# A change to a kernel

A Trainium2 kernel in raw Bass for eight cores. Each change is traced through the code before it is run; then its result is given, and at the end why.

## The inputs

From the reference program:

~~~python
kernel_name = 'mk_conv_preact_d4_conv_nhwc256_r4_4f69e1'
~~~

The reference program's inputs, by name, type and shape, before any split over the cores:

~~~text
x: float32 [2, 64, 64, 64]
L0_conv_kernel: float32 [3, 3, 2, 32, 64]
L0_conv_bias: float32 [64]
L1_conv_W: float32 [64, 64]
L2_conv_W: float32 [64, 64]
L3_conv_W_in: float32 [256, 64]
L3_conv_conv_w: float32 [128, 1, 4]
L3_conv_conv_b: float32 [128]
L3_conv_W_out: float32 [64, 128]
~~~

## The kernel

This version passes the check below. Parts that the changes do not touch are left out, as marked.

~~~python
from contextlib import ExitStack
import concourse.bass as bass
from concourse import mybir
F32 = mybir.dt.float32
F16 = mybir.dt.float16
U32 = mybir.dt.uint32
ALU = mybir.AluOpType
ACT = mybir.ActivationFunctionType
CORES = 8
B, IMG, C = 2, 64, 64
SHARES = CORES // B
T = IMG * IMG
HALVES = 2
HC = HALVES * C
HT = T // HALVES
HROWS = IMG // HALVES
QT = T // SHARES
SEAMS = SHARES
CTX = C // 2
LAYERS = 2
BANK = 512
CHUNKS = HT // BANK
TILES = T // 128
HTILES = HT // 128
DI = 128
TAPS = 4
GN_EPS = 1e-5
SIM_EPS = 1e-12
XN_SCALE = 256.0
P_SCALE = 2.0 ** 14
RELU_SCALE = P_SCALE ** 0.5 / XN_SCALE ** 2
T_SCALE = 16.0
EXPONENT = 0x7F800000
STEP_TILES = 4
STEPS = TILES // STEP_TILES
GROUPS = T // BANK
LSTEPS = GROUPS * STEPS
PCOLS = STEP_TILES * BANK
AHEAD = 4
R_SLOTS, P_SLOTS, H_SLOTS = 4, 4, 4
PAIRS = (0, 2, 6)
LAST_WHOLE = 4
FIRST_DVE_SQUARES = (0, 1, 3)
VALUE_STEPS = (2, 4)
def is_whole(step):
    return step < STEPS or step % (STEPS // HALVES) == STEPS // HALVES - 1 or step >= LSTEPS - LAST_WHOLE
def squared_by_dve(step):
    group, p = divmod(step, STEPS)
    if group == 0:
        return step in FIRST_DVE_SQUARES + (STEPS - 1,)
    return is_whole(step) and step < LSTEPS - LAST_WHOLE and (p == STEPS - 1 or group % 2 == 1)
def steps_done(kind, layer, step, others=False):
    return sum((kind(i) != others) * (layer + (i <= step)) for i in range(LSTEPS))
NORMED = (3, 2, 0, 1)
VALUES_ORDER = (3, 2, 0, 1)
SQUARED_BY_ACT = (slice(0, BANK), slice(BANK, 2 * BANK), slice(2 * BANK, 2 * BANK + BANK // 2))
SQUARED_BY_DVE = (slice(3 * BANK, HT), slice(2 * BANK + BANK // 2, 3 * BANK))
LOW_AHEAD_OF_POOL = 2
SPREAD_BANKS = (4, 5)
VBATCH = 4
VALUE_BATCHES = HTILES // VBATCH
ROWS = BANK // IMG
LEAD = TAPS
STRIP_ROWS = HROWS + 2
TAP_ROWS = {0: 0, 2: CTX, 1: 2 * CTX}
CENTRE_ROW = 3 * CTX
NORM_PACK = 4
LAST_ROW = (HTILES // NORM_PACK - 1) * HALVES
CONST_WIDTHS = (128, HC, 128, LAST_ROW + 32, SEAMS)
START_WARM = 13
WARM_PRODUCTS = ((0, 8), (10, 3), (6, 8), (10, 12))
OWN = 4
PIECE = QT // OWN
def half_of(h):
    return slice(h * C, (h + 1) * C)
def chunk(n):
    return slice(n * BANK, (n + 1) * BANK)
def own_piece(n):
    return slice(n * PIECE, (n + 1) * PIECE)
def strip_part(n):
    return 0 if n == 0 else n * ROWS + 2, (n + 1) * ROWS + 2
STRIP_INNER = slice(1, IMG - 1)
STRIP_EDGES = (
    (slice(TAP_ROWS[0], TAP_ROWS[0] + CTX), slice(IMG - 1, IMG)),
    (slice(TAP_ROWS[2], TAP_ROWS[2] + CTX), slice(0, 1)),
    (slice(TAP_ROWS[1], CENTRE_ROW + CTX), slice(0, IMG, IMG - 1)),
)
class Chain:
    def __init__(self, eng, sem):
        self.eng, self.sem, self.n = eng, sem, 0
    def link(self, ins):
        self.n += 1
        ins.then_inc(self.sem, 1)
        self.eng.wait_ge(self.sem, self.n)
def build(nc, x, x_strips, constants, conv_k, conv_b, w1, w2, w_in, dw_w, dw_b, w_out, out):
    with ExitStack() as ctx:
        def sb(name, shape, dt=F32):
            return ctx.enter_context(nc.sbuf_tensor(name, shape, dt))
        def sem(name):
            return ctx.enter_context(nc.semaphore(name))
        X = sb("X", [HC, HT])
        Xn = sb("Xn", [HC, HT])
        Hn, Hsq = sb("Hn", [HC, HT]), sb("Hsq", [HC, HT])
        XS = sb("XS", [128, T], F16)
        XR = sb("XR", [128, T], F16)
        TS = sb("TS", [128, HALVES, HTILES, 2 * C], F16)
# ... lines 107 to 118 left out
        y_unscale = sb("y_unscale", [HC, LAYERS])
        w_in_nat = sb("w_in_nat", [DI, 2, C])
        w_out_nat = sb("w_out_nat", [C, DI])
        dw = sb("dw", [DI, TAPS])
        dw_bias = sb("dw_bias", [DI, 1])
        w_taps_nat = sb("w_taps_nat", [DI, TAPS, C])
        w_taps = sb("w_taps", [128, 2, DI])
        gate_abs = sb("gate_abs", [DI, C])
        gate_max = sb("gate_max", [DI, 1])
        gate_pow = sb("gate_pow", [DI, 1])
        gate_inv = sb("gate_inv", [DI, 1])
        gate_unscale = sb("gate_unscale", [DI, 1])
        gate_nat = sb("gate_nat", [DI, C])
        gate_t = sb("gate_t", [C, DI])
        gate_hi = sb("gate_hi", [2 * C, DI], F16)
        gate_lo = sb("gate_lo", [2 * C, DI], F16)
        w_outT = sb("w_outT", [DI, C])
        bn = sb("bn", [HC, CHUNKS, 6])
        mv = sb("mv", [HC, 2])
        gmean = sb("gmean", [HC, 1])
        dev2 = sb("dev2", [HC, 1])
        eps, unread = sb("eps", [HC, 1]), sb("unread", [HC, 1])
        gvar = sb("gvar", [HC, 1])
        gstd = sb("gstd", [HC, 1])
        rstd0 = sb("rstd0", [HC, 1])
        newton = sb("newton", [HC, 1])
        rhalf = sb("rhalf", [HC, 1])
        mhalf = sb("mhalf", [HC, 1])
        rstd = sb("rstd", [HC, 1])
        nshift = sb("nshift", [HC, 1])
        row_of = sb("row_of", [128, HTILES, HC])
        n2, nrm, nrt, inv = (sb(n, [128, 128]) for n in ("n2", "nrm", "nrt", "inv"))
        TW = sb("TW", [128, HALVES, HTILES, C])
        Rr = [sb(f"R{i}", [128, PCOLS])[:] for i in range(R_SLOTS)]
        Pp = [sb(f"P{i}", [128, PCOLS])[:] for i in range(P_SLOTS)]
# ... lines 154 to 158 left out
        before = sb("before", [HC, TAPS - 1])
# ... lines 160 to 163 left out
        PS = ctx.enter_context(nc.psum_tensor("PS", [128, 8, BANK], F32))
        def value_sums(v):
            return PS[:, v, :].rearrange("p (k h d) -> p h k d", h=HALVES, d=C)
# ... lines 167 to 172 left out
        dve_step, epi_step = sem("dve_step"), sem("epi_step")
        wsq_ready, wnorm_ready, wstd_in, wstd_ready, wscaled_ready = (
            sem(n) for n in ("wsq_ready", "wnorm_ready", "wstd_in", "wstd_ready", "wscaled_ready"))
        wgate_ready, gate_lo_ready = sem("wgate_ready"), sem("gate_lo_ready")
        wtaps_ready, wtapsT_ready, w_last_ready = sem("wtaps_ready"), sem("wtapsT_ready"), sem("w_last_ready")
        stats_ready, gmean_ready, dev2_ready, gvar_ready, std_ready, norm_ready = (
            sem(n) for n in ("stats_ready", "gmean_ready", "dev2_ready", "gvar_ready", "std_ready", "norm_ready"))
        strip_dve_ready, strip_act_ready, conv_ready, x_updated = (
            sem(n) for n in ("strip_dve_ready", "strip_act_ready", "conv_ready", "x_updated"))
        h_ready, hsq_ready, hsq_dve_ready, n2_ready, n2max_ready, nrm_ready, inv_ready = (
            sem(n) for n in ("h_ready", "hsq_ready", "hsq_dve_ready", "n2_ready", "n2max_ready", "nrm_ready", "inv_ready"))
        bc_ready, xn_ready = sem("bc_ready"), sem("xn_ready")
        hi_ready = [sem(f"hi{h}_ready") for h in range(HALVES)]
        lo_ready = [sem(f"lo{h}_ready") for h in range(HALVES)]
        first_hi_crossed, first_lo_crossed = sem("first_hi_crossed"), sem("first_lo_crossed")
        keys_moved = [sem(f"keys{i}_moved") for i in range(CHUNKS)]
        queries_moved = [None] + [sem(f"queries{i}_moved") for i in range(1, GROUPS)]
        t_ready, thi_ready, tlo_ready = sem("t_ready"), sem("thi_ready"), sem("tlo_ready")
        s_ready, relu_done, sq_done, whole_ready, ph_done, pl_ready, pv_done, y_used, tw_ready = (
            sem(n) for n in ("s_ready", "relu_done", "sq_done", "whole_ready", "ph_done", "pl_ready", "pv_done", "y_used",
                             "tw_ready"))
        def wait_squared(eng, layer, step):
            if squared_by_dve(step):
                eng.wait_ge(whole_ready, steps_done(squared_by_dve, layer, step))
            else:
                eng.wait_ge(sq_done, steps_done(squared_by_dve, layer, step, others=True))
        def wait_split(eng, layer, step):
            eng.wait_ge(pl_ready, steps_done(is_whole, layer, step, others=True))
        def wait_weights_used(eng, layer, step):
            if is_whole(step):
                eng.wait_ge(pv_done, layer * LSTEPS + step + 1)
            else:
                wait_split(eng, layer, step)
        before_normed, before_ready, seq_first_ready, seq_second_ready, h_hi_ready, h_lo_ready = (
# ... lines 207 to 210 left out
        ZEROS = 5
        CONV_LOADS = 7
        block = ctx.enter_context(nc.Block())
        @block.sync
        def _(sp):
            for n in range(CHUNKS):
                sp.dma_start(X[:, chunk(n)], x[n]).then_inc(x_loaded[n], 16)
            sp.dma_start(consts[:], constants).then_inc(consts_loaded, 16)
            for n in range(CHUNKS):
                first, end = strip_part(n)
                sp.dma_start(strips[:, :, first:end, :], x_strips[:, :, first:end, :]).then_inc(strip_loaded[n], 16)
                if n == 0:
                    for kx in (0, 2):
# ... lines 224 to 229 left out
                    for h in range(HALVES):
                        sp.dma_start(conv_bias[half_of(h), :], conv_b.rearrange("(f o) -> f o", o=1)).then_inc(
                            conv_w_loaded, 16)
                if n == 1:
                    for l, w in enumerate((w1, w2)):
                        for h in range(HALVES):
                            sp.dma_start(w_diag[half_of(h), l, half_of(h)], w).then_inc(sim_w_loaded, 16)
            sp.dma_start(w_in_nat[:], w_in.rearrange("(s d) c -> d s c", s=2)).then_inc(ssm_w_loaded, 16)
            sp.dma_start(dw[:], dw_w.rearrange("d o k -> d (o k)")).then_inc(ssm_w_loaded, 16)
            sp.dma_start(dw_bias[:], dw_b.rearrange("(d o) -> d o", o=1)).then_inc(ssm_w_loaded, 16)
            sp.dma_start(w_out_nat[:], w_out).then_inc(ssm_w_loaded, 16)
            for layer in range(LAYERS):
                for i in range(CHUNKS):
                    own, cols = chunk(i), chunk(CHUNKS + i)
                    sp.wait_ge(hi_ready[1], layer * CHUNKS + i + 1)
                    sp.dma_start(XS[0:C, cols], XR[C:HC, cols]).then_inc(keys_moved[i], 16)
                    if i >= 1:
                        sp.wait_ge(lo_ready[0], layer * CHUNKS + i + 1)
                        sp.dma_start(XR[C:HC, own], XS[0:C, own]).then_inc(queries_moved[i], 16)
                        sp.dma_start(XR[0:C, own], XS[C:HC, own]).then_inc(queries_moved[i], 16)
                    sp.wait_ge(lo_ready[1], layer * CHUNKS + i + 1)
                    sp.dma_start(XR[0:C, cols], XS[C:HC, cols]).then_inc(queries_moved[CHUNKS + i], 16)
            for n in range(OWN):
                sp.wait_ge(x_final, n + 1)
# ... lines 254 to 256 left out
        def _(pool):
# ... lines 258 to 268 left out
            for side, ky in enumerate((0, 2)):
                for k in range(SEAMS):
                    nc.gpsimd.tensor_tensor(conv_seam[:, side, k, :], conv_w[:, ky, :],
                                            mask[:, k:k + 1].to_broadcast([128, C]), ALU.mult).then_inc(seam_w_ready, 1)
            pool.wait_ge(sim_w_loaded, 16 * LAYERS * HALVES)
            nc.gpsimd.tensor_tensor(w_sq[:], w_diag[:], w_diag[:], ALU.mult).then_inc(wsq_ready, 1)
            rows = half_of(1)
            for layer in range(LAYERS):
# ... lines 277 to 295 left out
        def _(act):
            def group_std(done):
                act.wait_ge(gmean_ready, done)
                nc.scalar.activation(dev2[:], PS[:, 6, 0:1], ACT.Square, bias=mv[:, 0:1], scale=-1.0).then_inc(dev2_ready, 1)
                act.wait_ge(gvar_ready, done)
                nc.scalar.activation(gstd[:], PS[:, 4, 0:1], ACT.Sqrt, bias=eps[:]).then_inc(std_ready, 1)
# ... lines 302 to 305 left out
            for n in range(CHUNKS):
                act.wait_ge(strip_loaded[n], 16)
                first, end = strip_part(n)
                part = strip[1][:, first:end, STRIP_INNER]
                nc.scalar.activation(part, part, ACT.Identity, bias=nshift[:], scale=rstd[:]).then_inc(strip_act_ready, 1)
            act.wait_ge(wstd_in, 1)
            nc.scalar.activation(w_pow[:], w_pow[:], ACT.Sqrt).then_inc(wstd_ready, 1)
            for layer in range(LAYERS):
# ... lines 314 to 325 left out
                for n, v in enumerate(VALUES_ORDER):
# ... lines 327 to 329 left out
                    act.wait_ge(t_ready, layer * VALUE_BATCHES + n + 1)
                    nc.scalar.activation(TW[:, :, v * VBATCH:(v + 1) * VBATCH, :], value_sums(v), ACT.Copy).then_inc(
                        tw_ready, 1)
                def high_part(i):
                    act.wait_ge(xn_ready, layer * CHUNKS + i + 1)
                    cols = chunk(i)
                    nc.scalar.activation(XS[0:C, cols], Xn[0:C, cols], ACT.Copy).then_inc(hi_ready[0], 1)
                    if i == 0:
                        nc.scalar.activation(XR[C:HC, cols], Xn[0:C, cols], ACT.Copy).then_inc(first_hi_crossed, 1)
                def relu(step, parts=range(2)):
                    at = layer * LSTEPS + step
                    if at >= R_SLOTS:
                        wait_squared(act, *divmod(at - R_SLOTS, LSTEPS))
                    for e in parts:
                        bank = PAIRS[(step * 2 + e) % len(PAIRS)]
                        act.wait_ge(s_ready, at * 2 + e + 1)
                        nc.scalar.activation(Rr[step % R_SLOTS][:, e * 2 * BANK:(e + 1) * 2 * BANK],
                                             PS[:, bank:bank + 2, :].rearrange("p z n -> p (z n)"),
                                             ACT.Relu, scale=RELU_SCALE).then_inc(relu_done, 1)
                def square(step):
                    at = layer * LSTEPS + step
                    act.wait_ge(relu_done, at * 2 + 2)
                    if at >= P_SLOTS:
                        wait_weights_used(act, *divmod(at - P_SLOTS, LSTEPS))
                    nc.scalar.activation(Pp[step % P_SLOTS], Rr[step % R_SLOTS], ACT.Square).then_inc(sq_done, 1)
                for i in range(CHUNKS - 1):
                    high_part(i)
# ... lines 357 to 373 left out
                nc.scalar.activation(Su[n], PS[:, n, 0:PIECE], ACT.Silu, bias=dw_bias[:, 0:1])
                nc.scalar.activation(Sz[n], PS[:, n, PIECE:2 * PIECE], ACT.Silu, scale=gate_unscale[:, 0:1]).then_inc(
                    silu_done, 1)
        @block.vector
        def _(dve):
            link = Chain(dve, dve_step).link
            for h in range(HALVES):
                nc.vector.memset(w_diag[half_of(h), :, half_of(1 - h)], 0.0).then_inc(zeros_ready, 1)
            nc.vector.memset(conv_w[TAP_ROWS[1]:TAP_ROWS[1] + CTX, 1, :], 0.0).then_inc(zeros_ready, 1)
            nc.vector.memset(conv_w[CENTRE_ROW:, 0:3:2, :], 0.0).then_inc(zeros_ready, 1)
            nc.vector.memset(eps[:], GN_EPS).then_inc(zeros_ready, 1)
            for n in range(CHUNKS):
                dve.wait_ge(x_loaded[n], 16)
                ins = nc.vector.bn_stats(bn[:, n, :], X[:, chunk(n)])
            link(ins)
            def group_norm(done, mean_column=0):
                nc.vector.bn_aggr(mv[:], bn[:].rearrange("p n s -> p (n s)")).then_inc(stats_ready, 1)
                dve.wait_ge(dev2_ready, done)
                nc.vector.tensor_copy(gmean[:], PS[:, 6, mean_column:mean_column + 1])
                dve.wait_ge(std_ready, done)
                nc.vector.reciprocal(rstd0[:], gstd[:])
                link(nc.vector.tensor_scalar(gvar[:], PS[:, 4, 0:1], GN_EPS, None, ALU.add))
                nc.vector.scalar_tensor_tensor(out=newton[:], in0=rstd0[:], scalar=rstd0[:, 0:1], in1=gvar[:],
                                               op0=ALU.mult, op1=ALU.mult)
                nc.vector.tensor_scalar(rhalf[:], rstd0[:], -0.5, None, ALU.mult)
                link(nc.vector.scalar_tensor_tensor(out=mhalf[:], in0=gmean[:], scalar=0.5, in1=rstd0[:],
                                                    op0=ALU.mult, op1=ALU.mult))
                nc.vector.scalar_tensor_tensor(out=rstd[:], in0=newton[:], scalar=-3.0, in1=rhalf[:],
                                               op0=ALU.add, op1=ALU.mult)
                nc.vector.scalar_tensor_tensor(out=nshift[:], in0=newton[:], scalar=-3.0, in1=mhalf[:],
                                               op0=ALU.add, op1=ALU.mult).then_inc(norm_ready, 1)
            def normalised(out_, in_, rows):
                return nc.vector.tensor_scalar(out_, in_, gmean[rows, 0:1], rstd[rows, 0:1], ALU.subtract, ALU.mult)
            group_norm(1, mean_column=1)
            dve.wait_ge(norm_ready, 1)
            for n in range(CHUNKS):
                dve.wait_ge(strip_loaded[n], 16)
                first, end = strip_part(n)
                part = strip[0][:, first:end, STRIP_INNER]
                normalised(part, part, slice(0, HC))
                for rows, edge in STRIP_EDGES:
                    part = strips[rows, :, first:end, edge]
                    ins = normalised(part, part, rows)
                ins.then_inc(strip_dve_ready, 1)
            def scale_value_weights():
                flat = "p l n -> p (l n)"
                dve.wait_ge(wnorm_ready, 1)
                nc.vector.tensor_scalar(w_pow[:].rearrange(flat), PS[:, 4, 0:LAYERS * HC], 1e-30, None,
                                        ALU.max).then_inc(wstd_in, 1)
                dve.wait_ge(wstd_ready, 1)
                bits = w_pow[:].rearrange(flat).bitcast(U32)
                link(nc.vector.tensor_scalar(bits, bits, EXPONENT, None, ALU.bitwise_and))
                mirrored = w_sq[:].rearrange(flat).bitcast(U32)
                link(nc.vector.tensor_scalar(mirrored, bits, EXPONENT, None, ALU.bitwise_xor))
                nc.vector.scalar_tensor_tensor(out=w_scaled[:], in0=w_diag[:], scalar=T_SCALE / 2, in1=w_sq[:],
                                               op0=ALU.mult, op1=ALU.mult).then_inc(wscaled_ready, 1)
            def output_scales():
                dve.wait_ge(wscaled_ready, 1)
                for l in range(LAYERS):
                    ins = nc.vector.scalar_tensor_tensor(out=w_sq[:, l, :], in0=w_pow[:, l, :],
                                                         scalar=1.0 / (T_SCALE * P_SCALE), in1=ident,
                                                         op0=ALU.mult, op1=ALU.mult)
                link(ins)
                link(nc.vector.tensor_reduce(out=y_unscale[:], in_=w_sq[:], axis=mybir.AxisListType.X, op=ALU.add))
            def last_weights():
                dve.wait_ge(ssm_w_loaded, 16 * 4)
                for i in range(TAPS):
                    ins = nc.vector.tensor_scalar(w_taps_nat[:, i, :], w_in_nat[:, 0, :], dw[:, TAPS - 1 - i:TAPS - i], None,
                                                  ALU.mult)
                ins.then_inc(wtaps_ready, 1)
                gate = w_in_nat[:, 1, :]
                link(nc.vector.scalar_tensor_tensor(out=gate_abs[:], in0=gate, scalar=-1.0, in1=gate, op0=ALU.mult,
# ... lines 446 to 451 left out
                nc.vector.tensor_scalar(gate_unscale[:], gate_pow[:], 1.0 / (T_SCALE * XN_SCALE), None, ALU.mult)
                nc.vector.tensor_scalar(gate_nat[:], gate, gate_inv[:, 0:1], T_SCALE, ALU.mult, ALU.mult).then_inc(
                    wgate_ready, 1)
            def split_gate():
                dve.wait_ge(w_last_ready, 1)
                for half in (half_of(0), half_of(1)):
                    nc.vector.tensor_tensor(gate_lo[half, :], gate_t[:], gate_hi[0:C, :], ALU.subtract).then_inc(
                        gate_lo_ready, 1)
            dve.wait_ge(conv_w_loaded, 16 * CONV_LOADS)
            for n in range(CHUNKS):
                dve.wait_ge(conv_ready, n + 1)
                nc.vector.scalar_tensor_tensor(out=X[:, chunk(n)], in0=PS[:, n, :], scalar=conv_bias[:, 0:1],
                                               in1=X[:, chunk(n)], op0=ALU.add, op1=ALU.add).then_inc(x_updated, 1)
                dve.wait_ge(x_updated, n + 1)
                ins = nc.vector.bn_stats(bn[:, n, :], X[:, chunk(n)])
                if n == 0:
                    scale_value_weights()
            link(ins)
            for layer in range(LAYERS):
                group_norm(layer + 2)
                dve.wait_ge(norm_ready, layer + 2)
                for n, i in enumerate(NORMED):
                    if n == CHUNKS - 1:
                        dve.wait_ge(n2_ready, layer + 1)
                        nc.vector.tensor_scalar(n2[:], PS[:, 7, 0:128], SIM_EPS, None, ALU.max).then_inc(n2max_ready, 1)
                    normalised(Hn[:, chunk(i)], X[:, chunk(i)], slice(0, HC)).then_inc(h_ready, 1)
                    if n < len(SQUARED_BY_DVE):
                        cols = SQUARED_BY_DVE[n]
                        dve.wait_ge(h_ready, layer * len(NORMED) + n + 1)
                        nc.vector.tensor_tensor(Hsq[:, cols], Hn[:, cols], Hn[:, cols], ALU.mult).then_inc(hsq_dve_ready, 1)
                dve.wait_ge(nrm_ready, layer + 1)
                link(nc.vector.reciprocal(nrm[:], nrm[:]))
                link(nc.vector.scalar_tensor_tensor(out=nrt[:], in0=nrm[:], scalar=-0.5 * XN_SCALE, in1=nrm[:],
                                                    op0=ALU.mult, op1=ALU.mult))
                link(nc.vector.tensor_tensor(nrt[:], nrt[:], n2[:], ALU.mult))
                nc.vector.scalar_tensor_tensor(out=inv[:], in0=nrt[:], scalar=1.5 * XN_SCALE, in1=nrm[:],
                                               op0=ALU.add, op1=ALU.mult).then_inc(inv_ready, 1)
                def value_parts(half):
                    dve.wait_ge(tw_ready, (layer + 1) * VALUE_BATCHES)
                    nc.vector.tensor_copy(TS[:, half, :, 0:C], TW[:, half]).then_inc(thi_ready, 1)
                    dve.wait_ge(thi_ready, layer * HALVES + half + 1)
                    nc.vector.tensor_tensor(TS[:, half, :, C:2 * C], TW[:, half], TS[:, half, :, 0:C],
                                            ALU.subtract).then_inc(tlo_ready, 1)
                def unit_vectors(i):
                    dve.wait_ge(bc_ready, layer * CHUNKS + i + 1)
                    cols = chunk(i)
                    nc.vector.tensor_tensor(Xn[:, cols], PS[:, SPREAD_BANKS[i % 2], :], Hn[:, cols], ALU.mult).then_inc(
                        xn_ready, 1)
                def low_part(i):
                    rows, cols = half_of(0), chunk(i)
                    dve.wait_ge(hi_ready[0], layer * CHUNKS + i + 1)
                    nc.vector.tensor_tensor(XS[C:HC, cols], Xn[rows, cols], XS[rows, cols], ALU.subtract).then_inc(
                        lo_ready[0], 1)
                    if i == 0:
                        dve.wait_ge(lo_ready[0], layer * CHUNKS + 1)
                        nc.vector.tensor_copy(XR[rows, cols], XS[C:HC, cols]).then_inc(first_lo_crossed, 1)
                unit_vectors(0)
                unit_vectors(1)
# ... lines 510 to 513 left out
                def part_hi(step):
                    at = layer * LSTEPS + step
                    wait_squared(dve, layer, step)
                    if at >= H_SLOTS:
                        dve.wait_ge(pv_done, at - H_SLOTS + 1)
                    nc.vector.tensor_copy(Ph[step % H_SLOTS], Pp[step % P_SLOTS]).then_inc(ph_done, 1)
                def part_lo(step):
                    dve.wait_ge(ph_done, steps_done(is_whole, layer, step, others=True))
                    nc.vector.tensor_tensor(Pl[step % H_SLOTS], Pp[step % P_SLOTS], Ph[step % H_SLOTS],
                                            ALU.subtract).then_inc(pl_ready, 1)
                def whole_square(step):
                    at = layer * LSTEPS + step
                    dve.wait_ge(relu_done, at * 2 + 2)
                    if at >= P_SLOTS:
                        wait_weights_used(dve, *divmod(at - P_SLOTS, LSTEPS))
                    relu = Rr[step % R_SLOTS]
                    nc.vector.tensor_tensor(Pp[step % P_SLOTS], relu, relu, ALU.mult).then_inc(whole_ready, 1)
                def epilogue(group, part):
                    rows, cols = half_of(group // CHUNKS), chunk(group % CHUNKS)
                    at = layer * GROUPS + group
                    if part == 0:
                        dve.wait_ge(pv_done, (at + 1) * STEPS)
                    else:
                        dve.wait_ge(epi_step, at + 1)
                    nc.vector.scalar_tensor_tensor(
                        out=X[rows, cols], in0=PS[part * C:(part + 1) * C, 4 + group % 2, :],
                        scalar=y_unscale[rows, layer:layer + 1], in1=X[rows, cols], op0=ALU.mult,
                        op1=ALU.add).then_inc(y_used if part else epi_step, 1)
                def statistics(n):
                    return nc.vector.bn_stats(bn[:, n, :], X[:, chunk(n)])
                for step in range(LSTEPS - LAST_WHOLE):
                    group, i = divmod(step, STEPS)
                    if squared_by_dve(step):
                        whole_square(step)
                    elif not is_whole(step):
                        part_hi(step)
                        part_lo(step)
                    if (layer, step) == (0, 6):
                        output_scales()
                    if (layer, step) == (0, 3 * STEPS + 1):
                        last_weights()
                    if (layer, step) == (1, 6):
                        split_gate()
                    if step in VALUE_STEPS:
                        value_parts(VALUE_STEPS.index(step))
                    if 1 <= group < GROUPS - 1 and i in (STEPS // 2, STEPS // 2 + 1):
                        epilogue(group - 1, i - STEPS // 2)
                    if CHUNKS < group < GROUPS - 1 and i == STEPS // 2 + 2:
                        dve.wait_ge(y_used, layer * GROUPS + group)
                        statistics(group - 1 - CHUNKS)
                for part in range(2):
                    epilogue(GROUPS - 2, part)
                dve.wait_ge(y_used, layer * GROUPS + GROUPS - 1)
                statistics(CHUNKS - 2)
                for part in range(2):
                    epilogue(GROUPS - 1, part)
                dve.wait_ge(y_used, (layer + 1) * GROUPS)
                link(statistics(CHUNKS - 1))
            group_norm(LAYERS + 2)
            dve.wait_ge(norm_ready, LAYERS + 2)
            own = half_of(0)
            for n in range(OWN):
                at = LEAD - 1 + n * PIECE
                normalised(seq[0:C, at:at + PIECE], X[own, own_piece(n)], own).then_inc(seq_first_ready, 1)
            for n in range(OWN):
                tokens = seq[0:C, LEAD - 1 + n * PIECE:LEAD - 1 + (n + 1) * PIECE]
                dve.wait_ge(seq_first_ready, n + 1)
                nc.vector.tensor_scalar(Hs[0:C, own_piece(n)], tokens, XN_SCALE, None, ALU.mult).then_inc(h_hi_ready, 1)
                dve.wait_ge(h_hi_ready, n + 1)
                nc.vector.scalar_tensor_tensor(out=Hs[C:2 * C, own_piece(n)], in0=tokens, scalar=XN_SCALE,
                                               in1=Hs[0:C, own_piece(n)], op0=ALU.mult, op1=ALU.subtract).then_inc(
                    h_lo_ready, 1)
            def into_image(n):
                dve.wait_ge(o_ready, n + 1)
                nc.vector.tensor_tensor(X[own, own_piece(n)], PS[0:C, 4 + n, 0:PIECE], X[own, own_piece(n)],
                                        ALU.add).then_inc(x_final, 1)
            for n in range(OWN):
                dve.wait_ge(silu_done, n + 1)
                nc.vector.scalar_tensor_tensor(out=Yg[n], in0=Su[n], scalar=4.0, in1=Sz[n],
                                               op0=ALU.mult, op1=ALU.mult).then_inc(gated_ready, 1)
                if n >= 1:
                    into_image(n - 1)
            into_image(OWN - 1)
        @block.tensor
        def _(pe):
            mm = nc.tensor.matmul
            def keep_warm(products):
                for _ in range(products):
                    mm(PS[:, 7, 0:128], ones[:], ones[:], start=True, stop=True)
            def group_means(done, means=quad_mean):
                keep_warm(WARM_PRODUCTS[done - 1][0])
                pe.wait_ge(stats_ready, done)
                ins = mm(PS[:, 6, 0:1], quad_mean, mv[:, 0:1], start=True, stop=True)
                if means is not quad_mean:
                    ins = mm(PS[:, 6, 1:2], means, mv[:, 0:1], start=True, stop=True)
                ins.then_inc(gmean_ready, 1)
                mm(PS[:, 4, 0:1], means, mv[:, 1:2], start=True, stop=False)
                pe.wait_ge(dev2_ready, done)
                mm(PS[:, 4, 0:1], means, dev2[:], start=False, stop=True).then_inc(gvar_ready, 1)
                keep_warm(WARM_PRODUCTS[done - 1][1])
            pe.wait_ge(ones_ready, 1)
# ... lines 615 to 619 left out
            for n in range(CHUNKS):
# ... lines 621 to 625 left out
                rest = slice(IMG, BANK) if seam_above else slice(0, BANK - IMG)
                def operand(h, ky, cols):
                    first = n * ROWS + ky + cols.start // IMG
                    return strip[h][:, first:first + (cols.stop - cols.start) // IMG, :].rearrange("p r w -> p (r w)")
# ... lines 630 to 638 left out
                for h in range(HALVES):
                    ins = mm(PS[half_of(h), n, :], conv_w[:, full_ky, :], operand(h, full_ky, slice(0, BANK)), start=False,
                             stop=True)
                ins.then_inc(conv_ready, 1)
                if n == 0:
                    pe.wait_ge(wsq_ready, 1)
                    mm(PS[:, 4, 0:LAYERS * HC], ones[:], w_sq[:].rearrange("p l n -> p (l n)"), start=True,
                       stop=True).then_inc(wnorm_ready, 1)
            def transpose_last_weights():
                pe.wait_ge(wtaps_ready, 1)
                for s in range(2):
                    nc.tensor.transpose(PS[:, 3, s * DI:(s + 1) * DI],
                                        w_taps_nat[:, 2 * s:2 * s + 2, :].rearrange("d t c -> d (t c)"), ident)
                pe.wait_ge(wgate_ready, 1)
                nc.tensor.transpose(PS[0:C, 3, 2 * DI:3 * DI], gate_nat[:], ident)
                nc.tensor.transpose(PS[:, 3, 3 * DI:3 * DI + C], w_out_nat[:], ident[0:C, 0:C]).then_inc(
                    wtapsT_ready, 1)
            for layer in range(LAYERS):
# ... lines 657 to 659 left out
                def values(v):
                    for i in range(VBATCH):
                        k = v * VBATCH + i
                        ins = mm(PS[:, v, i * HC:(i + 1) * HC],
                                 Hn[:, k * 128:(k + 1) * 128], w_scaled[:, layer, :], start=True, stop=True)
                    ins.then_inc(t_ready, 1)
                def spread(i):
                    if i >= 2:
                        pe.wait_ge(xn_ready, layer * CHUNKS + i - 1)
                    for k in range(STEP_TILES):
                        ins = mm(PS[:, SPREAD_BANKS[i % 2], k * 128:(k + 1) * 128], row_of[:, i * STEP_TILES + k, :], inv[:],
                                 start=True, stop=True)
                    ins.then_inc(bc_ready, 1)
                if layer == 0:
                    pe.wait_ge(rows_of_ready, HTILES // NORM_PACK)
                if layer == 0:
                    pe.wait_ge(wscaled_ready, 1)
                def wait_normed(v):
                    pe.wait_ge(h_ready, layer * len(NORMED) + NORMED.index(v) + 1)
                def squared_norms(cols, start=False, stop=False):
                    for k in range(cols.start // 128, cols.stop // 128):
                        at = LAST_ROW - k // NORM_PACK * HALVES
                        rows = slice(k % NORM_PACK * 32, (k % NORM_PACK + 1) * 32)
                        ins = mm(PS[rows, 7, 0:128], tile_rows[:, at:at + 32], Hsq[:, k * 128:(k + 1) * 128],
                                 start=start, stop=stop)
                    return ins
# ... lines 686 to 690 left out
                for n in range(2):
                    pe.wait_ge(hsq_ready, layer * len(SQUARED_BY_ACT) + n + 1)
                    squared_norms(SQUARED_BY_ACT[n], start=(n == 0))
                pe.wait_ge(hsq_dve_ready, layer * len(SQUARED_BY_DVE) + 1)
                squared_norms(SQUARED_BY_DVE[0])
                pe.wait_ge(hsq_ready, (layer + 1) * len(SQUARED_BY_ACT))
                squared_norms(SQUARED_BY_ACT[2], stop=True)
                pe.wait_ge(hsq_dve_ready, (layer + 1) * len(SQUARED_BY_DVE))
                squared_norms(SQUARED_BY_DVE[1], stop=True).then_inc(n2_ready, 1)
                for v in other_values:
# ... lines 701 to 705 left out
                def similarities(step):
                    group, p = divmod(step, STEPS)
                    queries, at = chunk(group), layer * LSTEPS + step
                    if group == 0:
                        half, i = divmod(p, CHUNKS)
                        pe.wait_ge(lo_ready[half], layer * CHUNKS + i + 1)
                        if half == 1:
                            pe.wait_ge(keys_moved[i], (layer + 1) * 16)
                        elif i == 0:
                            pe.wait_ge(first_hi_crossed, layer + 1)
                            pe.wait_ge(first_lo_crossed, layer + 1)
                    elif p == 0:
                        pe.wait_ge(queries_moved[group], (layer + 1) * (32 if group < CHUNKS else 16))
                    for jj in range(STEP_TILES):
                        pair = step * 2 + jj // 2
                        bank = PAIRS[pair % len(PAIRS)] + jj % 2
                        if jj % 2 == 0 and pair >= len(PAIRS):
                            pe.wait_ge(relu_done, layer * LSTEPS * 2 + pair - len(PAIRS) + 1)
                        if step == 0 and jj == 0:
                            pe.wait_ge(tw_ready, (layer + 1) * VALUE_BATCHES)
                        j = p * STEP_TILES + jj
                        keys = XS[:, j * 128:(j + 1) * 128]
                        mm(PS[:, bank, :], keys, XS[:, queries], start=True, stop=False)
                        ins = mm(PS[:, bank, :], keys, XR[:, queries], start=False, stop=True)
                        if jj % 2 == 1:
                            ins.then_inc(s_ready, 1)
                def weighted_sums(step):
                    group, p = divmod(step, STEPS)
                    at = layer * GROUPS + group
                    wait_split(pe, layer, step)
                    if p == 0 and at >= 2:
                        pe.wait_ge(y_used, at - 1)
                    if group == 1:
                        pe.wait_ge(tlo_ready, layer * HALVES + p * STEP_TILES // HTILES + 1)
                    for jj in range(STEP_TILES):
                        half, tile = divmod(p * STEP_TILES + jj, HTILES)
                        for part in (Ph, Pl):
                            ins = mm(PS[:, 4 + group % 2, :], TS[:, half, tile, :],
                                     part[step % H_SLOTS][:, jj * BANK:(jj + 1) * BANK],
                                     start=(p == 0 and jj == 0 and part is Ph),
                                     stop=(p == STEPS - 1 and jj == STEP_TILES - 1 and part is Pl))
                    ins.then_inc(pv_done, 1)
                def whole_weighted_sums(step):
                    group, p = divmod(step, STEPS)
                    wait_squared(pe, layer, step)
                    if step == 0:
                        pe.wait_ge(xn_ready, (layer + 1) * CHUNKS)
                    for jj in range(STEP_TILES):
                        half, tile = divmod(p * STEP_TILES + jj, HTILES)
                        ins = mm(PS[half_of(jj % 2), 4 + group % 2, :], TW[:, half, tile, :],
                                 Pp[step % P_SLOTS][:, jj * BANK:(jj + 1) * BANK], start=(p == 0 and jj < 2),
                                 stop=(p == STEPS - 1 and jj >= STEP_TILES - 2))
                    ins.then_inc(pv_done, 1)
                for step in range(LSTEPS):
                    for similar in range(0 if step == 0 else step + AHEAD, min(step + AHEAD + 1, LSTEPS)):
                        similarities(similar)
                    if is_whole(step):
                        whole_weighted_sums(step)
                    else:
                        weighted_sums(step)
            group_means(LAYERS + 2)
            pe.wait_ge(w_last_ready, 1)
            pe.wait_ge(gate_lo_ready, 2)
            pe.wait_ge(before_ready, 2)
            def out_product(n):
                pe.wait_ge(gated_ready, n + 1)
                mm(PS[0:C, 4 + n, 0:PIECE], w_outT[:], Yg[n], start=True, stop=True).then_inc(o_ready, 1)
            for n in range(OWN):
                pe.wait_ge(seq_first_ready, n + 1)
                pe.wait_ge(seq_second_ready, n + 1)
                at = LEAD - 1 + n * PIECE
                for s in range(2):
                    mm(PS[:, n, 0:PIECE], w_taps[:, s, :], seq[:, at - 2 * s:at - 2 * s + PIECE], start=(s == 0),
                       stop=(s == 1))
                pe.wait_ge(h_lo_ready, n + 1)
                mm(PS[:, n, PIECE:2 * PIECE], gate_hi[:], Hs[:, own_piece(n)], start=True, stop=False)
                mm(PS[:, n, PIECE:2 * PIECE], gate_lo[:], Hs[:, own_piece(n)], start=False, stop=True).then_inc(uz_ready, 1)
                if n >= 2:
                    out_product(n - 2)
            for n in range(OWN - 2, OWN):
                out_product(n)
_WEIGHTS = ['L0_conv_kernel', 'L0_conv_bias', 'L1_conv_W', 'L2_conv_W', 'L3_conv_W_in', 'L3_conv_conv_w',
            'L3_conv_conv_b', 'L3_conv_W_out']
def kernel(**inputs):
# ... lines 790 to 805 left out
        rows = turned.reshape(HALVES, HT, C).transpose(0, 2, 1).reshape(HC, HT)
# ... lines 807 to 819 left out
    args = [nc.dram_tensor(name, a.shape, _mybir.dt.from_np(a.dtype), kind="ExternalInput").ap()
            for name, a in cores[0].items()]
    args.append(nc.dram_tensor("out_0_dram", (C, QT), _mybir.dt.float32, kind="ExternalOutput").ap())
# ... lines 823 to 827 left out
~~~

## The check

Each version is built for the chip and then run in the instruction-level simulator with its race detector on. The run must end, and the outputs must be finite and agree with the reference within bounds. A version can fail by a data race, a semaphore race, a deadlock, NaN or inf, wrong values, a read of memory that it has not written, or a refusal by the build. The simulator fills memory that was never written with NaN and refuses most reads of bytes that still belong to an earlier tile. The race detector takes semaphore waits and drains, with what follows from them, as order. Queue order serves between TensorE's matmuls and transposes, except in the row-tile case below; on another engine it does not order a compute instruction's write after an earlier compute instruction's read, whatever the distance. It also counts as data races, when nothing orders them, two engines on one PSUM bank and 32-partition quadrant, reads included; two matmuls from different row tiles of one tiling mode into one bank and quadrant; and two Pool instructions in which different Q7 cores both read or both write the same 16 partitions, the cores being counted from each operand's start partition. A wait on an engine's compute instruction covers its earlier compute instructions. Most reads of SBUF or PSUM bytes last written under another tensor's name are refused, padding included.

## Change 1, to the kernel above

~~~diff
--- before.py
+++ after.py
@@ -40,6 +40,8 @@
 R_SLOTS, P_SLOTS, H_SLOTS = 4, 4, 4
 PAIRS = (0, 2, 6)
 LAST_WHOLE = 4
+LAST_APART = 2
+LAST_BANKS = (4, 6)
 FIRST_DVE_SQUARES = (0, 1, 3)
 VALUE_STEPS = (2, 4)
 def is_whole(step):
@@ -75,6 +77,9 @@
     return slice(h * C, (h + 1) * C)
 def chunk(n):
     return slice(n * BANK, (n + 1) * BANK)
+SHARED_COLS = [chunk(n) for n in range(CHUNKS - 1)] + [
+    slice(HT - BANK, HT - BANK // 2), slice(HT - BANK // 2, HT)]
+WITHIN_HALVES = (slice(0, BANK // 2), slice(BANK // 2, BANK))
 def own_piece(n):
     return slice(n * PIECE, (n + 1) * PIECE)
 def strip_part(n):
@@ -133,7 +138,7 @@
         gate_hi = sb("gate_hi", [2 * C, DI], F16)
         gate_lo = sb("gate_lo", [2 * C, DI], F16)
         w_outT = sb("w_outT", [DI, C])
-        bn = sb("bn", [HC, CHUNKS, 6])
+        bn = sb("bn", [HC, len(SHARED_COLS), 6])
         mv = sb("mv", [HC, 2])
         gmean = sb("gmean", [HC, 1])
         dev2 = sb("dev2", [HC, 1])
@@ -188,6 +193,7 @@
         keys_moved = [sem(f"keys{i}_moved") for i in range(CHUNKS)]
         queries_moved = [None] + [sem(f"queries{i}_moved") for i in range(1, GROUPS)]
         t_ready, thi_ready, tlo_ready = sem("t_ready"), sem("thi_ready"), sem("tlo_ready")
+        last_half_summed, last_added = sem("last_half_summed"), sem("last_added")
         s_ready, relu_done, sq_done, whole_ready, ph_done, pl_ready, pv_done, y_used, tw_ready = (
             sem(n) for n in ("s_ready", "relu_done", "sq_done", "whole_ready", "ph_done", "pl_ready", "pv_done", "y_used",
                              "tw_ready"))
@@ -386,8 +392,8 @@
                 dve.wait_ge(x_loaded[n], 16)
                 ins = nc.vector.bn_stats(bn[:, n, :], X[:, chunk(n)])
             link(ins)
-            def group_norm(done, mean_column=0):
-                nc.vector.bn_aggr(mv[:], bn[:].rearrange("p n s -> p (n s)")).then_inc(stats_ready, 1)
+            def group_norm(done, mean_column=0, entries=len(SHARED_COLS)):
+                nc.vector.bn_aggr(mv[:], bn[:, 0:entries, :].rearrange("p n s -> p (n s)")).then_inc(stats_ready, 1)
                 dve.wait_ge(dev2_ready, done)
                 nc.vector.tensor_copy(gmean[:], PS[:, 6, mean_column:mean_column + 1])
                 dve.wait_ge(std_ready, done)
@@ -404,7 +410,7 @@
                                                op0=ALU.add, op1=ALU.mult).then_inc(norm_ready, 1)
             def normalised(out_, in_, rows):
                 return nc.vector.tensor_scalar(out_, in_, gmean[rows, 0:1], rstd[rows, 0:1], ALU.subtract, ALU.mult)
-            group_norm(1, mean_column=1)
+            group_norm(1, mean_column=1, entries=CHUNKS)
             dve.wait_ge(norm_ready, 1)
             for n in range(CHUNKS):
                 dve.wait_ge(strip_loaded[n], 16)
@@ -468,7 +474,7 @@
                     scale_value_weights()
             link(ins)
             for layer in range(LAYERS):
-                group_norm(layer + 2)
+                group_norm(layer + 2, entries=CHUNKS if layer == 0 else len(SHARED_COLS))
                 dve.wait_ge(norm_ready, layer + 2)
                 for n, i in enumerate(NORMED):
                     if n == CHUNKS - 1:
@@ -534,13 +540,13 @@
                     if part == 0:
                         dve.wait_ge(pv_done, (at + 1) * STEPS)
                     else:
-                        dve.wait_ge(epi_step, at + 1)
+                        dve.wait_ge(epi_step, layer * (GROUPS - 1) + group + 1)
                     nc.vector.scalar_tensor_tensor(
                         out=X[rows, cols], in0=PS[part * C:(part + 1) * C, 4 + group % 2, :],
                         scalar=y_unscale[rows, layer:layer + 1], in1=X[rows, cols], op0=ALU.mult,
                         op1=ALU.add).then_inc(y_used if part else epi_step, 1)
                 def statistics(n):
-                    return nc.vector.bn_stats(bn[:, n, :], X[:, chunk(n)])
+                    return nc.vector.bn_stats(bn[:, n, :], X[:, SHARED_COLS[n]])
                 for step in range(LSTEPS - LAST_WHOLE):
                     group, i = divmod(step, STEPS)
                     if squared_by_dve(step):
@@ -565,10 +571,24 @@
                     epilogue(GROUPS - 2, part)
                 dve.wait_ge(y_used, layer * GROUPS + GROUPS - 1)
                 statistics(CHUNKS - 2)
-                for part in range(2):
-                    epilogue(GROUPS - 1, part)
-                dve.wait_ge(y_used, (layer + 1) * GROUPS)
-                link(statistics(CHUNKS - 1))
+                def add_last(bank, within, nth):
+                    group = GROUPS - 1
+                    rows, first = half_of(group // CHUNKS), group % CHUNKS * BANK
+                    cols = slice(first + within.start, first + within.stop)
+                    for part in range(2):
+                        nc.vector.scalar_tensor_tensor(
+                            out=X[rows, cols], in0=PS[part * C:(part + 1) * C, bank, within],
+                            scalar=y_unscale[rows, layer:layer + 1], in1=X[rows, cols], op0=ALU.mult,
+                            op1=ALU.add).then_inc(last_added, 1)
+                        dve.wait_ge(last_added, (layer * 3 + nth) * 2 + part + 1)
+                dve.wait_ge(pv_done, (layer + 1) * LSTEPS - LAST_APART)
+                add_last(4 + (GROUPS - 1) % 2, slice(0, BANK), 0)
+                for n, within in enumerate(WITHIN_HALVES):
+                    dve.wait_ge(last_half_summed, layer * 2 + n + 1)
+                    add_last(LAST_BANKS[n], within, n + 1)
+                    ins = statistics(CHUNKS - 1 + n)
+                dve.sem_inc(y_used, 1)
+                link(ins)
             group_norm(LAYERS + 2)
             dve.wait_ge(norm_ready, LAYERS + 2)
             own = half_of(0)
@@ -745,6 +765,25 @@
                                      start=(p == 0 and jj == 0 and part is Ph),
                                      stop=(p == STEPS - 1 and jj == STEP_TILES - 1 and part is Pl))
                     ins.then_inc(pv_done, 1)
+                def last_sums():
+                    group = GROUPS - 1
+                    pe.wait_ge(y_used, layer * GROUPS + group)
+                    pe.wait_ge(relu_done, (layer + 1) * LSTEPS * 2)
+                    for cols, bank in zip(WITHIN_HALVES, LAST_BANKS):
+                        for step in range(LSTEPS - LAST_APART, LSTEPS):
+                            wait_squared(pe, layer, step)
+                            for jj in range(STEP_TILES):
+                                half, tile = divmod(step % STEPS * STEP_TILES + jj, HTILES)
+                                ins = mm(PS[half_of(jj % 2), bank, cols], TW[:, half, tile, :],
+                                         Pp[step % P_SLOTS][:, jj * BANK + cols.start:jj * BANK + cols.stop],
+                                         start=(step == LSTEPS - LAST_APART and jj < 2),
+                                         stop=(step == LSTEPS - 1 and jj >= STEP_TILES - 2))
+                            if bank == LAST_BANKS[-1]:
+                                ins.then_inc(pv_done, 1)
+                        if bank == LAST_BANKS[0]:
+                            ins.then_inc(last_half_summed, 1)
+                    pe.wait_ge(pv_done, (layer + 1) * LSTEPS)
+                    pe.sem_inc(last_half_summed, 1)
                 def whole_weighted_sums(step):
                     group, p = divmod(step, STEPS)
                     wait_squared(pe, layer, step)
@@ -754,15 +793,16 @@
                         half, tile = divmod(p * STEP_TILES + jj, HTILES)
                         ins = mm(PS[half_of(jj % 2), 4 + group % 2, :], TW[:, half, tile, :],
                                  Pp[step % P_SLOTS][:, jj * BANK:(jj + 1) * BANK], start=(p == 0 and jj < 2),
-                                 stop=(p == STEPS - 1 and jj >= STEP_TILES - 2))
+                                 stop=(step in (LSTEPS - LAST_APART - 1, group * STEPS + STEPS - 1) and jj >= STEP_TILES - 2))
                     ins.then_inc(pv_done, 1)
-                for step in range(LSTEPS):
+                for step in range(LSTEPS - LAST_APART):
                     for similar in range(0 if step == 0 else step + AHEAD, min(step + AHEAD + 1, LSTEPS)):
                         similarities(similar)
                     if is_whole(step):
                         whole_weighted_sums(step)
                     else:
                         weighted_sums(step)
+                last_sums()
             group_means(LAYERS + 2)
             pe.wait_ge(w_last_ready, 1)
             pe.wait_ge(gate_lo_ready, 2)
~~~

### Trace

1. Hunks in order.
 - New constants `LAST_APART = 2`, `LAST_BANKS = (4, 6)`.
 - `SHARED_COLS`: columns 0:512, 512:1024, 1024:1536, 1536:1792, 1792:2048. `WITHIN_HALVES`: 0:256, 256:512.
 - `bn` grows from 4 to 5 entries of 6.
 - New semaphores `last_half_summed`, `last_added`.
 - `group_norm` takes `entries`; call 1 uses 4, and the layer loop uses 4 then 5. The final call takes the default 5.
 - `epi_step` wait counts 7 per layer. `statistics` uses `SHARED_COLS`.
 - DVE tail: `add_last` replaces the group 7 epilogues, and `dve.sem_inc(y_used, 1)` is added.
 - PE: `last_sums` replaces whole sums for steps 62 and 63. The loop ends at 61 and `stop` moves.

2. Constants: CHUNKS 4, GROUPS 8, STEPS 8, LSTEPS 64. Group 7 owns steps 56..63 and bank 4+7%2 = 5. `is_whole` holds for 59 and for 60..63.

3. Are all similarities still issued? Step 0 issues 0..4, step 30 issues 34, step 59 issues 63. Steps 60 and 61 have empty ranges, so dropping steps 62 and 63 from the loop drops no `similarities`. `s_ready` still reaches 128 per layer.

4. Bank 5 group. Step 56 starts it in `weighted_sums` with M=128. The last matmuls into it are those of step 61, where `step in (61, 63)` sets stop on jj 2 and 3. Groups 0 to 6 keep `group * STEPS + STEPS - 1`. DVE waits `pv_done >= (layer+1)*64 - 2`: 62, then 126. That is exactly step 61's increment, so DVE reads of bank 5 follow its last write, and PE then works only in banks 4 and 6 in `last_sums`.

5. Bank 4 before reuse. Group 6 used it, and DVE reads it in `epilogue(6, 0)` and `epilogue(6, 1)`. PE waits `y_used >= layer*8 + 7`: the seventh part-1 epilogue gives 7, and in layer 1 gives 15 provided layer 0 ended at 8 (step 9). Part 1 follows a wait on part 0, so both reads are covered.

6. Bank 6 before reuse. Similarity pairs put it in use for pair%3 = 2; the last is pair 125, read by ACT in `relu`. `pe.wait_ge(relu_done, (layer+1) * LSTEPS * 2)` waits for 128 or 256, every relu of the layer. This also covers bank 7 before the following `keep_warm`, and DVE touches neither bank at the time of that wait.

7. Could those waits deadlock? `relu(63)` needs step 59 squared and `s_ready` of step 63, issued by PE at step 59. `square(62)` needs `pl_ready` of 58 and `square(63)` needs `pv_done >= 60`, both reached before `last_sums`. DVE reaches epilogue 6 with `pv_done` 56, without needing 62. The ACT order of calls is in left-out lines, but none of the printed conditions for steps up to 63 depends on step 62 or 63 sums. No cycle is seen.

8. Accumulation in `last_sums`. For bank 4, step 62 jj 0 starts partitions 0:64 and jj 1 starts 64:128. Per the Trainium skill's PSUM page, `first_mm` clears the bank only on the quadrants written, so jj 1 does not clear jj 0's bits. jj 2 and 3 and all of step 63 accumulate. The same repeats in bank 6, columns 256:512. Tiles: step 62 has p=6, indices 24..27, half 1 tiles 8..11; step 63 gives tiles 12..15. `Pp` slots 2 and 3, slices jj*512+0:256 then +256:512. Every product of the two steps appears once. All contractions span 128 rows, so there are no different row tiles.

9. Semaphores in `last_sums`. The bank 4 pass ends with `last_half_summed` 1. The bank 6 pass increments `pv_done` to 63 after step 62 and 64 after step 63. Could the plain `pe.sem_inc` run early, being a sequencer action? `pe.wait_ge(pv_done, (layer+1) * LSTEPS)` stands before it, so the last matmul has completed; the earlier increment is covered too. Values 1, 2, then 3, 4 match `layer*2 + n + 1`.
 Is `Pp` released too soon? Slot 2's next user is step 2 of layer 1 and waits `pv_done >= 63`; that increment lies in the second pass, after both readings of slot 2. Slot 3 waits 64 likewise.
 On DVE, `y_used` is 7 and has been waited for before `dve.sem_inc` makes it 8. Next increments are issued by DVE later. PE's wait in layer 1, group 1 is at-1 = 8, and the sem_inc stands after all `last_added` waits, so bank 5 has been read.

10. `epi_step`: layer 0 increments for groups 0..6, giving 7. Layer 1 group 0 waits 7+0+1 = 8, group 6 waits 14. Counts agree.

11. `add_last`. Call nth 0: wants 1, 2; nth 1: 3, 4; nth 2: 5, 6; layer 1 begins at 7. Each add is waited for before the next, so the repeated read and write of `X[64:128, 1536:2048]` is ordered. Call 1 covers 1536:1792 from bank 4 columns 0:256; call 2 covers 1792:2048 from bank 6 columns 256:512. Each reads partitions 0:64 and 64:128, which hold even and odd jj. One PSUM operand, one SBUF operand and a scalar on the same quadrant as `X`: one tensor input from PSUM, within the skill's limit. Step 62 and 63 values add to bank 5's 56..61, giving the same mathematical sum.

12. Statistics. `statistics(3)` reads 1536:1792 after call 1's waits; `statistics(4)` reads 1792:2048 after call 2's. Rows 0:64 there came from group 3. The second write of `X` does not touch columns that `statistics(3)` may still read. `link(ins)` attaches to the last bn_stats and its wait covers the earlier one. The interposed `sem_inc` claims nothing about bn.
 Is entry 4 read unwritten? Calls 1 and 2 take 4 entries; call 3 follows layer 0's writes of all five, call 4 those of layer 1.
 Are unequal pieces combined rightly? Entries of 512 and 256 columns need count weights. The Trainium skill does not say what the six numbers hold. Six per entry, for a result of a mean and variance, is consistent with two count, mean and spread triples, which would weight correctly. This stays the residual risk.

13. Next bank uses. `group_means` writes bank 7 at once (step 6), then waits `stats_ready`, raised after `link(ins)`, before writing banks 6 and 4. DVE's reads of them finished under `last_added`. TW rewrites in layer 1 follow `t_ready` from later PE matmuls. Hidden ACT and Pool lines may wait on `y_used`; 8 per layer is preserved and comes after every X addition.

14. Space grows by 24 bytes per partition, and two semaphores are added. Weighing: no fault found. The riskiest access is PE's write of bank 6 over similarity data, closed by `pe.wait_ge(relu_done, (layer + 1) * LSTEPS * 2)`. What remains uncertain is the aggregation of unequal counts and left-out lines. The forecast is a pass.

Verdict before the run: it passes the check (chance of passing: 85 in 100).

### Result

The version passed the check.

## Why change 1 passed

A near version deadlocked:

~~~text
DeadlockException: Deadlock detected!
simulate(): machine quiescent with 9 timeline(s) still parked — deadlock:
  Core 0: DVE waits for an instruction of its own.
  Core 0: DVE is stuck at I-1789 (TensorScalarPtr, kernel.py:544): epi_step (Sem118) is 8 and must be >= 9. DVE I-1819 (TensorScalarPtr, kernel.py:544) would add 1, but comes 18 instructions after this wait, on the same engine; 5 more instructions would add to it.
  Core 0: PE is stuck at I-3795 (EventSemaphore, just before kernel.py:763): pl_ready (Sem175) is 44 and must be >= 45. DVE I-1794 (TensorTensor, kernel.py:528) would add 1, but comes 3 instructions after I-1789, where DVE is stuck; 33 more instructions would add to it.
[cut]
~~~

From that version to this one:

~~~diff
--- before.py
+++ after.py
@@ -541,5 +541,5 @@
                         dve.wait_ge(pv_done, (at + 1) * STEPS)
                     else:
-                        dve.wait_ge(epi_step, at + 1)
+                        dve.wait_ge(epi_step, layer * (GROUPS - 1) + group + 1)
                     nc.vector.scalar_tensor_tensor(
                         out=X[rows, cols], in0=PS[part * C:(part + 1) * C, 4 + group % 2, :],
~~~

The easiest place to break was a count. The old tail ran `epilogue(GROUPS - 1, part)`, whose part 0 incremented `epi_step`. `add_last` increments `last_added` instead, so `epi_step` gains seven per layer (groups 0 to 6), not eight. Semaphore counts carry across layers. The line that keeps this right is `dve.wait_ge(epi_step, layer * (GROUPS - 1) + group + 1)`: layer 1, group 0 waits for 7 + 0 + 1 = 8, which its own part 0 supplies.

The near version kept `at + 1`, which is 8 + 0 + 1 = 9. Its message says exactly this: `epi_step` "is 8 and must be >= 9", with the next increment later on the same engine. PE parks behind it: layer 0 gives 39 `pl_ready` increments, and layer 1 steps 8, 9, 10, 12 and 13 give five more, making 44, while step 14 needs 45. That rule comes from the code and the message.

`y_used` lost its eighth increment too; `dve.sem_inc(y_used, 1)` restores it after the last `last_added` wait. On PE, banks 4 and 6 are reused only after `pe.wait_ge(y_used, layer * GROUPS + group)` and `pe.wait_ge(relu_done, (layer + 1) * LSTEPS * 2)`. Removing these lines was not run.

The trace in hindsight. Step 10 decided the point that the near version shows: 7 increments per layer, a wait of 8 for layer 1 group 0 and 14 for group 6. Steps 5, 6, 9 and 11 close the bank, release and X-order risks, and their counts hold on recount. Step 12 guessed at what the six `bn_stats` numbers hold; the pass settles that the check accepts mixed 512- and 256-column entries, though not the chip's arithmetic. Steps 7 and 13 leaned partly on left-out ACT and Pool lines; the pass shows no deadlock or reported race through them in the simulator.

To carry over. When a change takes one caller of a repeated epilogue away, recount every semaphore that epilogue incremented, per layer, and check the first wait of the second layer, where a stale per-layer total first bites.
